# A change to a kernel

A Trainium2 kernel in raw Bass. Each change is traced through the code before it is run; then its result is given, and at the end why.

## The inputs

From the reference program:

~~~python
kernel_name = 'mk_metaformer_d2_conv_nhwc768_r4_6e9143'
~~~

The reference program's inputs, by name, type and shape:

~~~text
x: float32 [8, 16, 16, 192]
L0_conv_w_qkv: float32 [576, 192]
L0_conv_b_qkv: float32 [576]
L0_conv_w_proj: float32 [192, 192]
L0_conv_b_proj: float32 [192]
L0_ffn_Wg: float32 [32, 192]
L0_ffn_e_bias: float32 [32]
L0_ffn_W_gate_up: float32 [32, 192, 928]
L0_ffn_W_down: float32 [32, 464, 192]
L0_ffn_Wsg: float32 [192, 928]
L0_ffn_Wsu: float32 [192, 928]
L0_ffn_Wsd: float32 [928, 192]
L1_conv_Wq: float32 [192, 192]
L1_conv_bq: float32 [192]
L1_conv_Wk: float32 [192, 192]
L1_conv_bk: float32 [192]
L1_conv_Wv: float32 [192, 192]
L1_conv_bv: float32 [192]
L1_conv_Wo: float32 [192, 192]
L1_conv_bo: float32 [192]
L1_ffn_norm1_w: float32 [192]
L1_ffn_w_qkv: float32 [192, 288]
L1_ffn_w_out: float32 [192, 192]
L1_ffn_norm2_w: float32 [192]
L1_ffn_w_router: float32 [192, 16]
L1_ffn_w_gate_up: float32 [16, 192, 768]
L1_ffn_w_down: float32 [16, 384, 192]
~~~

## The kernel

This version passes the check below. Parts that the changes do not touch are left out, as marked.

~~~python
from contextlib import ExitStack
import numpy as np
import concourse.bass as bass
from concourse import mybir
P = 128
B, IMG, C = 8, 16, 192
NT = B * IMG * IMG // P
TOK = NT * P
NH, HD = 12, 16
WIN = 7
KC, KP, KH = 2, C // 2, C - P
E0, I0, IS0, TOP0, CAP = 32, 464, 928, 6, 48
SLOT = 64
NPAIR = E0 // 2
DC0 = 4
DP0 = I0 // DC0
SC = IS0 // DP0
# ... lines 18 to 35 left out
CF = {}
CB = {}
def _lay(table, items):
    at = 0
# ... lines 40 to 47 left out
def constants():
# ... lines 49 to 51 left out
    def put(arr, table, name, val):
        at, n = table[name]
# ... lines 54 to 96 left out
        self.last_of_tile = {}
        for t, width, k0, kw, pieces, mask in kinds:
# ... lines 99 to 102 left out
        self.batches = []
# ... lines 104 to 107 left out
        self.batch_of = {u: b for b, us in enumerate(self.batches) for u in us}
        self.by_dve = (self.n + 1) // 2
        self.by_act = self.n // 2
NEIGH = Attention([(0, 2, 0, KW0, [(0, P, 0), (P, KW0 - P, 1)], ("mask_n", 0)),
                   (1, 2, 2 * P - KW0, KW0, [(0, KW0 - P, 2), (KW0 - P, P, 1)], ("mask_n", 2 * KW0))])
WINDOW = Attention([(0, 4, 0, P, [(0, P, 0)], ("mask_w", 0)),
                    (1, 4, P, P, [(0, P, 1)], ("mask_w", 0))])
CAUSAL = Attention([(0, 4, 0, P, [(0, P, 0)], ("mask_c0", 0)),
# ... lines 116 to 118 left out
def build(nc, d, out):
    ctx = ExitStack()
    with ctx:
# ... lines 122 to 127 left out
        def cst(name):
            at, n = CF[name]
            return cf[:, at:at + n]
        def cstb(name, off=0, n=None):
            at, m = CB[name]
            return cb[:, at + off:at + off + (n if n is not None else m - off)]
# ... lines 134 to 139 left out
        wqkv = sb("wqkv", [KP, KC, 3 * C])
        wproj = sb("wproj", [KP, KC, C])
# ... lines 142 to 150 left out
        R = sb("R", [P, E1 * (GU1 + DN1)])
# ... lines 152 to 154 left out
        def carve(words, at_end):
            if at_end:
                high[0] -= words
                start = high[0]
            else:
                start = low[0]
                low[0] += words
            assert low[0] <= high[0], (low, high)
            return R[:, start:start + words]
# ... lines 164 to 167 left out
        wsd = carve(SC * C, False).rearrange("p (c f) -> p c f", c=SC)
# ... lines 169 to 174 left out
        xn = carve(2 * C, True).rearrange("p (t c) -> p t c", t=2)
        xnT_all = carve(KC * 2 * P, True).rearrange("p (k t) -> p k t", k=KC)
        xnT = xnT_all[0:KP, :, :]
        qk_parts = carve(4 * NH * P // 2, True).bitcast(BF16).rearrange("p (r s e) -> p r s e", s=8, e=HD)
        qkT = carve(2 * NH * P, True).bitcast(BF16).rearrange("p (h t) -> p h t", h=2 * NH)
        v_sb = carve(3 * NH * HV, True).rearrange("p (v h e) -> p v h e", v=3, h=NH)
        probs = carve(3 * 512, True).rearrange("p (b k) -> p b k", b=3)
        probsT = carve(4 * 512, True).rearrange("p (b k) -> p b k", b=4)
# ... lines 183 to 188 stand in the diff
                  .rearrange("p (e s) -> p e s", e=E0) for t in range(2)]
        hT_words = carve(SC * 2 * P, True)
        hT = hT_words[0:DP0, :].rearrange("p (c t) -> p c t", c=SC)
        comb_s = hT_words.bitcast(BF16).rearrange("p (t j k) -> p t j k", t=2, j=NPAIR)
        neg_max = sb("neg_max", [P, 4, 4])
        rden = sb("rden", [P, 2, NH])
# ... lines 195 to 199 left out
        sig = sb("sig", [P, 2, E0])
# ... lines 201 to 203 left out
        mask = sb("mask", [P, 2, E0])
        mask_b = sb("mask_b", [P, 2, E0], BF16)
        before0 = sb("before0", [P, E0], BF16)
        tokinfo = sb("tokinfo", [P, 2, 3], BF16)
        wsum = sb("wsum", [P, 2, 2])
        pos = sb("pos", [P, 2, E0])
# ... lines 210 to 213 left out
        scratch = sb("scratch", [P, 16])
# ... lines 215 to 240 left out
        place_i = sb("place_i", [P, 2], I32)
        places = sb("places", [P, NSORT])
        place_f = sb("place_f", [P, 2])
        tile_n = sb("tile_n", [P, NSORT])
# ... lines 245 to 251 stand in the diff
        sorted_x = nc.dram_tensor("sorted_x", [NSORT * P, ROW1], F32)
        token_y = nc.dram_tensor("token_y", [2 * TOK + 2 * P, C], F32)
        rows0_t = rows0[:, :].rearrange("(i t p) c -> i p t c", t=2, p=P)
        S = {}
        def s(name):
            if name not in S:
                S[name] = sem(name)
            return S[name]
        def per_image(a, name):
            return {"scores": a.n, "max": a.n, "exp": a.n, "pt": a.n, "pv": 2 * NB, "pta": a.by_act, "ptd": a.by_dve,
                    "read": 2, "norm": 2, "ot": 2, "den": 2, "qkT": 4 if a is CAUSAL else 6, "qkTa": 3,
                    "qkTd": 1 if a is CAUSAL else 3, "qkv": 2 if a is CAUSAL else 3,
                    "v": 0 if a is CAUSAL else 1}.get(name, 1)
        def psem(name):
            return s(f"att_{name}")
        def count(a, name, i, k):
# ... lines 268 to 270 left out
            before = B * per_image(NEIGH, name) + (per_image(WINDOW, name) if a is CAUSAL else 0)
            return i * turn + (before + k)
        def await_(eng, a, name, i, k):
            eng.wait_ge(psem(name), count(a, name, i, k))
# ... lines 275 to 312 left out
        def k_ap(a, h, k0, kw):
            return qkT[:, NH + (h // REP if a is CAUSAL else h), k0:k0 + kw]
        def v_ap(a, h, vt):
            return v_causal[:, vt, h // REP, :] if a is CAUSAL else v_sb[:, vt, h, :]
        def piece_cols(pieces, width):
# ... lines 318 to 326 stand in the diff
                q, k = q[1:], k[1:]
            return order
        def run(steps):
            for step in steps:
                step()
        def split_qk(a, i, link):
            nq, nk = 2 * NH, 2 * qk_rows(a, 0)[2]
# ... lines 334 to 339 left out
            def first():
                await_(nc.vector, a, "read", i, 2)
                if a is WINDOW and not isinstance(i, int):
                    await_(nc.vector, CAUSAL, "qkT", i - 1, per_image(CAUSAL, "qkT"))
                link(nc.vector.tensor_copy(one(2, 0), f))
            def last():
                link.inc(nc.vector.tensor_tensor(one(0, 5), f[:, 0:nq], one(0, 1), ALU.subtract))
                link(nc.vector.tensor_tensor(one(1, 4), f[:, nq:nq + nk], one(1, 1), ALU.subtract))
# ... lines 348 to 351 left out
            def places_k():
                nc.vector.tensor_copy(part(1, 3, 2, 2), part(1, 0).to_broadcast([P, nk, 2, HD]))
                nc.vector.tensor_copy(part(1, 2, 2, 5), part(1, 1).to_broadcast([P, nk, 2, HD]))
                nc.vector.tensor_copy(one(1, 6), one(1, 4)).then_inc(psem("parts"), 1)
            return [first,
# ... lines 357 to 365 stand in the diff
                        row = k0 + h0 - NH + h if is_k else q0 + h0 + h
                        ins = nc.tensor.transpose(bank[:, :].bitcast(BF16)[:, (h * 2 + t) * P:(h * 2 + t + 1) * P],
# ... lines 368 to 386 stand in the diff
                    ins = nc.tensor.matmul(bank[:, g * kw:(g + 1) * kw], q_ap(h, t), k_ap(a, h, k0, kw),
                                           start=False, stop=(g == len(heads) - 1))
                ins.then_inc(psem("scores"), 1)
# ... lines 390 to 395 stand in the diff
                    else:
                        await_(pe, a, "pta", i, u // 2)
                for (c0, _, _), at in piece_cols(pieces, len(heads)):
                    for g in range(len(heads)):
                        ins = nc.tensor.transpose(PT[u % 2][:, at + g * P:at + (g + 1) * P],
                                                  probs[:, u % 3, g * kw + c0:g * kw + c0 + P], ident)
                ins.then_inc(psem("pt"), 1)
            def pv(b):
                us = a.batches[b]
                t, width, pieces = a.groups[us[0]][0], len(a.groups[us[0]][1]), a.groups[us[0]][4]
                if b == 0:
                    await_(pe, a, "qkTa", i, per_image(a, "qkTa"))
                    await_(pe, a, "qkTd", i, per_image(a, "qkTd"))
                if b == 0 and a is not CAUSAL:
                    await_(pe, a, "v", i, 1)
                for u in us:
                    await_(pe, a, "pta" if u % 2 else "ptd", i, u // 2 + 1)
                for k, ((_, _, vt), at) in enumerate(piece_cols(pieces, width)):
                    for u in us:
                        for g, h in enumerate(a.groups[u][1]):
                            j, col = h % 4, (h // 4) * P
                            ins = nc.tensor.matmul(OB[t][j * HV:(j + 1) * HV, col:col + P], v_ap(a, h, vt),
                                                   probsT[:, u % 4, at + g * P:at + (g + 1) * P],
                                                   start=(k == 0), stop=(k == len(pieces) - 1))
                ins.then_inc(psem("pv"), 1)
            def denominators(t):
                await_(pe, a, "ot", i, t + 1)
                for b in range(NB):
                    ins = nc.tensor.transpose(OB[t][:, b * P:(b + 1) * P], oT[:, t, b * P:(b + 1) * P], ident)
                ins.then_inc(psem("den"), 1)
# ... lines 426 to 451 stand in the diff
            _, heads, _, _, pieces, _ = a.groups[u]
            w = len(heads) * P
            if all(n == P for _, n, _ in pieces):
                return copy(probsT[:, u % 4, 0:len(pieces) * w], PT[u % 2][:, 0:len(pieces) * w])
            for (_, n, _), at in piece_cols(pieces, len(heads)):
                ins = copy(probsT[0:n, u % 4, at:at + w], PT[u % 2][0:n, at:at + w])
            return ins
        def attention_dve(dve, a, i, link, between={}):
            def copy_pt(u):
                await_(dve, a, "pt", i, u + 1)
                if u >= 4:
                    await_(dve, a, "pv", i, a.batch_of[u - 4] + 1)
                copies_pt(nc.vector.tensor_copy, a, u).then_inc(psem("ptd"), 1)
            def normalise(t):
                await_(dve, a, "den", i, t + 1)
                ov = OB[t][:, 0:NH * HV].rearrange("p (h e) -> p h e", e=HV)
                link(nc.vector.reciprocal(rden[:, t, :], ov[:, :, HD]))
                nc.vector.tensor_tensor(o_sb[:, t, :].rearrange("p (h e) -> p h e", e=HD), ov[:, :, 0:HD],
                                        rden[:, t, :].unsqueeze(2).to_broadcast([P, NH, HD]), ALU.mult)\
                    .then_inc(psem("norm"), 1)
            for u in range(a.n + 2):
                if u < a.n:
                    _, heads, _, kw, _, _ = a.groups[u]
# ... lines 475 to 493 stand in the diff
            for u in range(a.n + 2):
                if u in before:
                    before[u]()
                if u < a.n:
                    _, heads, _, kw, _, _ = a.groups[u]
                    await_(act, a, "max", i, u + 1)
                    if u >= 3:
# ... lines 501 to 507 stand in the diff
                    v = u - 2
                    await_(act, a, "pt", i, v + 1)
# ... lines 510 to 517 stand in the diff
                .then_inc(psem("oTc"), 1)
        def qk_copies_act(act, a, i):
            def step(n, h0, heads, bank):
                await_(act, a, "qkT", i, n + 1)
                nc.scalar.activation(qkT[:, h0:h0 + heads, :].rearrange("p h t -> p (h t)"),
                                     bank[:, :].bitcast(BF16)[:, 0:heads * 256], ACT.Copy,
                                     scale=float(HD) ** -0.5).then_inc(psem("qkTa"), 1)
            return [lambda n=n, g=g: step(n, *g[1:]) for n, g in enumerate(head_groups(a)) if not g[0]]
        def qk_copies_dve(dve, a, i):
            def step(n, h0, heads, bank):
                await_(dve, a, "qkT", i, n + 1)
                nc.vector.tensor_copy(qkT[:, h0:h0 + heads, :].rearrange("p h t -> p (h t)"),
                                      bank[:, :].bitcast(BF16)[:, 0:heads * 256]).then_inc(psem("qkTd"), 1)
            return [lambda n=n, g=g: step(n, *g[1:]) for n, g in enumerate(head_groups(a)) if g[0]]
        def transpose_rows(rows, first, second):
            nc.tensor.transpose(M0[:, first:first + P], rows[:, 0:P], ident)
            for k in range(2):
                ins = nc.tensor.matmul(M0[half(k), second:second + P], rows[:, P:C], ident, start=True, stop=True)
# ... lines 536 to 565 stand in the diff
            for t, bank in qk_banks(a):
                await_(dve, a, "qkv", i, t + 1)
                nc.vector.tensor_tensor(qk.rearrange("p (s t h) e -> p s t (h e)", s=2, t=2)[:, :, t, :],
                                        bank[:, 0:2 * C].rearrange("p (s n) -> p s n", s=2),
                                        brow[:, 0:2 * C].rearrange("p (s n) -> p s n", s=2), ALU.add)\
                    .then_inc(psem("read"), 1)
            await_(dve, a, "qkv", i, 3)
# ... lines 573 to 579 left out
        def turns(eng, n, body, first=0):
# ... lines 581 to 585 left out
        def image_x(i):
            return x_all[:, bass.ds(2 * i, 2), :]
        def two(psum_cols):
            return psum_cols.rearrange("p (t c) -> p t c", t=2)
# ... lines 590 to 614 left out
        BACK = 4
# ... lines 616 to 618 left out
        def _(sp):
# ... lines 620 to 622 left out
            sp.dma_start(wqkv[:, :, :], chunked(d["L0_conv_w_qkv"])).then_inc(s("wqkv_loaded"), 16)
            sp.dma_start(brow[:, :], d["brow0"]).then_inc(s("wqkv_loaded"), 16)
            sp.dma_start(y0_words[:, 0:NCB], d["cb"]).then_inc(s("cb_loaded"), 16)
            sp.dma_start(wproj[:, :, :], chunked(d["L0_conv_w_proj"])).then_inc(s("wproj_loaded"), 16)
# ... lines 627 to 630 left out
            sp.dma_start(wsd[:, :, :], d["shared_dn"].rearrange("p (c n) -> p c n", c=SC)).then_inc(s("wsd_loaded"), 16)
# ... lines 632 to 637 left out
            for dst, src in ((wqkvf, chunked(d["L1_ffn_w_qkv"])), (wof, chunked(d["L1_ffn_w_out"])),
                             (norm_w, d["norm_w"]), (wr1, chunked(d["L1_ffn_w_router"]))):
                sp.dma_start(dst[:, :, :], src).then_inc(s("wf_loaded"), 16)
# ... lines 641 to 648 left out
            sp.wait_ge(s("a_done"), B + 1)
            for dst, src in ((wqkv, chunked(d["L1_conv_w"])), (wproj, chunked(d["L1_conv_Wo"])), (brow, d["brow1"])):
                sp.dma_start(dst[:, :] if len(dst.shape) == 2 else dst[:, :, :], src).then_inc(s("wc_loaded"), 16)
# ... lines 652 to 660 left out
            sp.wait_ge(s("b_y"), NPAIR // 2)
# ... lines 662 to 674 left out
            for b in range(BACK):
                n0, n1 = b * NT // BACK, (b + 1) * NT // BACK
                for k in range(2):
                    sp.dma_start(y_back[:, k, n0:n1, :], ty[k][:, n0:n1, :]).then_inc(s(f"back{b}"), 16)
# ... lines 679 to 684 left out
        def _(pool):
            def root(link, src, eps):
                link(nc.gpsimd.tensor_tensor(rstd[:, :], src, cst("neg")[:, eps:eps + 2], ALU.add))
                return nc.gpsimd.tensor_tensor(rstd[:, :], rstd[:, :], cst("neg")[:, 0:2], ALU.pow)
# ... lines 689 to 711 left out
            pool.wait_ge(s("b_rows_rest"), 16 * (NPAIR - 2))
# ... lines 713 to 715 left out
            def c_root(link, name, k, src, eps):
                pool.wait_ge(s(name), k)
                root(link, src, eps).then_inc(s("c_rstd"), 1)
# ... lines 719 to 756 left out
            with pool.Fori(0, NSORT // 2) as n:
                pool.wait_ge(s("f_yc"), n + 2)
                nc.gpsimd.tensor_tensor(scratch[:, 9:10], cst("back"), cst("back"), ALU.add).then_inc(s("f_go"), 1)
                for r in range(2):
                    pool.indirect_dma_start(out=token_y[:, :],
                                            out_offset=bass.IndirectOffsetOnAxis(place_i[:, r:r + 1], 0),
                                            in_=y_f[:, r, :], in_offset=None).then_inc(s("f_stored"), 16)
                pool.wait_ge(s("f_go"), n + 1)
        @block.scalar
# ... lines 766 to 778 stand in the diff
                act.wait_ge(s("a_logits"), i + 1)
                nc.scalar.activation(expl[:, :, :], two(M1[:, 0:2 * E0]), ACT.Exp, scale=-1.0).then_inc(s("a_expl"), 1)
                for g in range(GP):
                    act.wait_ge(s("a_gu"), GP * i + g + 1)
                    if g >= 3:
# ... lines 784 to 789 stand in the diff
            def b_rows(jj):
                act.wait_ge(s("b_xT"), jj + 1)
                nc.scalar.activation(xsT[:, :, :, :], M0[:, :].rearrange("p (r k t) -> p r k t", r=2, k=KC),
                                     ACT.Copy).then_inc(s("b_xTc"), 1)
            act.wait_ge(s("b_rows_first"), 16 * 2)
            nc.scalar.activation(xs[:, :, :], slot_rows[:, 0:2, 0:C], ACT.Copy).then_inc(s("b_x"), 1)
            b_rows(0)
            def b_body(jj, more):
                for r in range(2):
                    act.wait_ge(s(f"b_gu{r}"), 2 * jj + 1)
                    nc.scalar.activation(h_sb[:, r, :], (S0, O0)[r][:, 0:I0], ACT.Silu).then_inc(s(f"b_silu{r}"), 1)
# ... lines 801 to 803 left out
                nc.scalar.activation(hTs[0:DP0, 0, :], PT[0][0:DP0, :], ACT.Copy).then_inc(s("b_hTc0"), 1)
            turns(act, NPAIR // 2, b_body)
            def c_copy(k):
                act.wait_ge(s("c_xT"), k)
                copy_pair(xnT).then_inc(s("c_xTc"), 1)
# ... lines 809 to 839 left out
            def f_rows(n):
                act.wait_ge(s("f_xT"), n + 2)
                nc.scalar.activation(xsT[0:KP, :, :, :], M0[0:KP, :].rearrange("p (r k t) -> p r k t", r=2, k=KC),
                                     ACT.Copy).then_inc(s("f_xTc"), 1)
            f_rows(0)
            def f_body(n, more):
# ... lines 846 to 850 left out
                nc.scalar.activation(hTs[:, 0, 0:FF], PT[0][:, 0:FF], ACT.Copy).then_inc(s("f_hTc0"), 1)
# ... lines 852 to 855 left out
        def _(dve):
# ... lines 857 to 868 left out
            for n, (name, by) in enumerate(ahead):
                nc.vector.memset(scratch[:, n + 1:n + 2], 0.0).then_inc(s(name), by)
            def a_norm(link, i, k):
                return (lambda: ln_stats(link, i, s("a_var")),
                        lambda: (dve.wait_ge(s("a_rstd"), k), ln_apply(xn, i).then_inc(s("a_xn"), 1)))
# ... lines 874 to 883 left out
            nc.vector.tensor_copy(empty[:, :, C], cst("place")[:, NT:NT + 2]).then_inc(s("set"), 1)
            dve.wait_ge(s("wqkv_loaded"), 32)
            conv_qkv_dve(dve, NEIGH, brow, 0)
            run(split_qk(NEIGH, 0, link))
            link.end()
            dve.wait_ge(s("set"), 1)
            nc.vector.memset(onehot[0][:, :, :], 0.0)
            nc.vector.memset(onehot[1][:, :, :], 0.0)
            run(qk_copies_dve(dve, NEIGH, 0))
# ... lines 893 to 914 stand in the diff
                ln_apply(row0, i).then_inc(s("a_tn"), 1)
                if more:
                    conv_qkv_dve(dve, NEIGH, brow, i + 1)
                    run(split_qk(NEIGH, i + 1, link))
                dve.wait_ge(s("a_expl"), i + 1)
                if first:
# ... lines 921 to 935 left out
                nc.vector.tensor_copy(mask_b[:, :, :], mask[:, :, :]).then_inc(s("a_mask"), 1)
                link(nc.vector.tensor_tensor(expl[:, :, :], sig[:, :, :], mask[:, :, :], ALU.mult))
                link(nc.vector.tensor_reduce(wsum[:, :, 0], expl[:, :, :], AX, ALU.add))
                link(nc.vector.tensor_scalar(wsum[:, :, 0], wsum[:, :, 0], 1e-20, None, ALU.add))
                link(nc.vector.reciprocal(wsum[:, :, 1], wsum[:, :, 0]))
                for t in range(2):
# ... lines 942 to 961 stand in the diff
                    a_tail(link, i)
                elif not first:
                    link.end()
            a_body(0, True, True)
            turns(dve, B, a_body, first=1)
            nc.vector.scalar_tensor_tensor(ids_f[:, :], ids_acc[:, :, 0], float(P), ids_acc[:, :, 1], ALU.mult, ALU.add)\
# ... lines 968 to 979 left out
            def b_body(jj, more):
# ... lines 981 to 987 left out
                nc.vector.tensor_copy(hTs[0:DP0, 1, :], PT[1][0:DP0, :]).then_inc(s("b_hTc1"), 1)
# ... lines 989 to 993 left out
                nc.vector.memset(scratch[:, 14:15], 0.0).then_inc(s("b_yc"), 1)
# ... lines 995 to 1002 left out
            dve.wait_ge(s("b_rows_rest"), 16 * (NPAIR - 2))
# ... lines 1004 to 1014 left out
            def c_norm(i, k):
                dve.wait_ge(s("c_rstd"), k)
                ln_apply(xn, i).then_inc(s("c_xn"), 1)
# ... lines 1018 to 1025 left out
            def c_body(i, more):
                link = Links(dve, s("c_link"), i, LINKS["C"])
                link.base = link.base + C_FIRST
                await_(dve, WINDOW, "proj", i, 1)
# ... lines 1030 to 1033 left out
                nc.vector.memset(scratch[:, 13:14], 0.0).then_inc(s("c_u"), 1)
# ... lines 1035 to 1041 left out
                rms(0, xn, 4 * i + 3).then_inc(s("c_xn"), 1)
                nq = 15 * HD
                for t, bank in ((0, S0), (1, S1)):
                    await_(dve, CAUSAL, "qkv", i, t + 1)
                    raw = bank[:, 0:nq].rearrange("p (h e) -> p h e", e=HD)
                    q0, k0, nk = qk_rows(CAUSAL, t)
                    for wait, dst, tab in ((link.inc, rope_c, "cos"), (link, rope_s, "sin")):
                        wait(nc.vector.tensor_tensor(dst, raw, cst(tab)[:, t * HD:(t + 1) * HD].unsqueeze(1)
# ... lines 1050 to 1057 left out
                    nc.vector.tensor_copy(v_causal[:, t, :, 0:HD],
                                          bank[:, nq:nq + NKV * HD].rearrange("p (h e) -> p h e", e=HD))\
                        .then_inc(psem("read"), 1)
# ... lines 1061 to 1070 left out
                await_(dve, CAUSAL, "proj", i, 1)
                link(nc.vector.tensor_tensor(u_sb[:, :, :], u_sb[:, :, :], two(M1[:, 0:2 * C]), ALU.add))
                nc.vector.memset(scratch[:, 13:14], 0.0).then_inc(s("c_u"), 1)
# ... lines 1074 to 1167 left out
            def f_body(n, more, first=False):
# ... lines 1169 to 1173 left out
                nc.vector.scalar_tensor_tensor(places[:, bass.ds(2 * n, 2)], place_f[:, :], float(TOK), xf[:, :, C],
                                               ALU.mult, ALU.add).then_inc(s("f_place"), 1)
# ... lines 1176 to 1181 left out
                nc.vector.tensor_copy(hTs[:, 1, 0:FF], PT[1][:, 0:FF]).then_inc(s("f_hTc1"), 1)
# ... lines 1183 to 1188 left out
                nc.vector.tensor_copy(y_f[:, :, :], two(M1[:, 0:2 * C])).then_inc(s("f_yc"), 1)
            f_body(0, True, True)
            turns(dve, NSORT // 2, f_body, first=1)
            for b in range(BACK):
                dve.wait_ge(s(f"back{b}"), 32)
                n0, n1 = b * NT // BACK, (b + 1) * NT // BACK
                for k in range(2):
# ... lines 1196 to 1199 left out
                    if k == 0:
                        dve.wait_ge(s("g_link"), n1)
        @block.tensor
        def _(pe):
            pe.wait_ge(s("cf_loaded"), 16)
# ... lines 1205 to 1217 stand in the diff
            pe.wait_ge(s("shared_loaded"), 16)
# ... lines 1219 to 1229 stand in the diff
                        rows = rows_of(k, 0)
# ... lines 1231 to 1243 stand in the diff
                                rows, at = rows_of(k, part), (2 * g + c) * DP0
                                ins = nc.tensor.matmul(GATE[g % 3][part][0:DP0, c * 256:(c + 1) * 256],
# ... lines 1246 to 1282 stand in the diff
                pe.wait_ge(s("b_x"), jj + 1)
                for r in range(2):
                    ins = transpose_rows(xs[:, r, :], r * 256, r * 256 + P)
                ins.then_inc(s("b_xT"), 1)
            def b_gate_up(jj):
                for r in range(2):
# ... lines 1289 to 1291 left out
                    banks = ((S0, S1), (O0, O1))[r]
# ... lines 1293 to 1329 left out
            pe.wait_ge(s("b_done"), LINKS["B"] * (NPAIR // 2))
            pe.wait_ge(s("wc_loaded"), 16 * 3)
            pe.wait_ge(s("wf_loaded"), 16 * 4)
            def c_comb(i, t):
                pe.wait_ge(s("c_onehot"), 2 * i + t + 1)
                for j in range(NPAIR):
                    for k0, k1 in (((0, 2), (2, 3)) if j == 0 else ((2, 3), (0, 2))):
                        ins = nc.tensor.matmul(COMB[t][:, 0:(k1 - k0) * C], comb_s[:, t, j, :],
                                               y0_all[:, j, k0:k1, :].rearrange("p s c -> p (s c)"),
                                               start=(j == 0 and k0 == 0), stop=(j == NPAIR - 1 and k0 == 0))
                ins.then_inc(s("c_comb"), 1)
            def c_norm(src, k):
                pe.wait_ge(*src)
                transpose_pair(pe, xn).then_inc(s("c_xT"), 1)
                pe.wait_ge(s("c_xTc"), k)
# ... lines 1345 to 1351 stand in the diff
            def c_body(i, more):
                if more:
                    c_comb(i + 1, 0)
                c_norm((s("c_xn"), 2 * i + 2), 3 * i + 2)
                for t, bank in ((0, S0), (1, S1)):
                    for k in range(KC):
                        ins = nc.tensor.matmul(bank[:, 0:18 * HD], xnT[:, k, t * P:(t + 1) * P], wqkvf[:, k, :],
                                               start=(k == 0), stop=(k == KC - 1))
                    ins.then_inc(psem("qkv"), 1)
                if more:
                    c_comb(i + 1, 1)
                transpose_qk(pe, CAUSAL, i)
# ... lines 1364 to 1370 stand in the diff
                project(pe, CAUSAL, wof, i)
                if more:
                    transpose_qk(pe, WINDOW, i + 1)
                pe.wait_ge(s("c_mr"), i + 1)
# ... lines 1375 to 1389 left out
            tri, ones = cstb("tri"), cstb("ones")
# ... lines 1391 to 1393 left out
            nc.tensor.matmul(T1[:, 0:E1], ones, before_all[:, NT, :], start=True, stop=True).then_inc(s("e_pos"), 1)
# ... lines 1395 to 1495 left out
~~~

## The check

Each version is built for the chip and then run in the instruction-level simulator with its race detector on. The run must end, and the outputs must be finite and agree with the reference within bounds. A version can fail by a data race, a semaphore race, a deadlock, NaN or inf, wrong values, a read of memory that it has not written, or a refusal by the build. The simulator fills memory that was never written with NaN and refuses most reads of bytes that still belong to an earlier tile.

## Change 1, to the kernel above

~~~diff
--- before.py
+++ after.py
@@ -183,6 +183,7 @@
         o_sb = carve(2 * C, True).rearrange("p (t c) -> p t c", t=2)
         oT = carve(2 * NB * P, True).rearrange("p (t c) -> p t c", t=2)
         row0 = carve(2 * (C + E0), True).rearrange("p (t c) -> p t c", t=2)
+        headT = carve(KC * 2 * P, True).rearrange("p (k t) -> p k t", k=KC)[0:KP, :, :]
         y0_words = carve(NPAIR * 3 * C // 2, True)
         y0_all = y0_words.bitcast(BF16).rearrange("p (j s c) -> p j s c", j=NPAIR, s=3)
         onehot = [y0_words[:, t * E0 * SLOT // 2:(t + 1) * E0 * SLOT // 2].bitcast(BF16)
@@ -245,7 +246,12 @@
         y_back = R[:, 0:2 * NT * C].rearrange("p (k n c) -> p k n c", k=2, n=NT)
         BK = [ctx.enter_context(nc.psum_tensor(f"bank{j}", [P, 512], F32)) for j in range(8)]
         S0, S1, T0, T1, O0, O1, M0, M1 = BK
-        SCORE, PT, OB, COMB = [S0, S1, M0, M1], [T0, T1], [O0, O1], [T0, M1]
+        PT, OB, COMB = [T0, T1], [O0, O1], [T0, M1]
+        def score_banks(a):
+            return [S0, S1, M0] if a is NEIGH else [S0, S1, M0, M1]
+        def score_bank(a, u):
+            return score_banks(a)[u % len(score_banks(a))]
+        POS, IDS = 2 * C, 2 * C + 2 * E0
         GATE = [(T0, T1), (O0, O1), (S0, S1)]
         GP = SC // 2
         rows0 = nc.dram_tensor("rows0", [TOK, C + E0], F32)
@@ -318,9 +324,10 @@
             order = sorted(range(len(pieces)), key=lambda c: -pieces[c][1])
             return [(pieces[c], k * width * P) for k, c in enumerate(order)]
         def head_groups(a):
-            q = [(False, h, 4, (S0, S1, O0)[n]) for n, h in enumerate(range(0, NH, 4))]
+            qb, kb = ((S0, O0, T0), (S1, O1, T1)) if a is NEIGH else ((S0, S1, O0), (T0, T1, O1))
+            q = [(False, h, 4, qb[n]) for n, h in enumerate(range(0, NH, 4))]
             k = [(True, NH, NKV, T1)] if a is CAUSAL else \
-                [(True, NH + h, 4, (T0, T1, O1)[n]) for n, h in enumerate(range(0, NH, 4))]
+                [(True, NH + h, 4, kb[n]) for n, h in enumerate(range(0, NH, 4))]
             order = []
             while q or k:
                 order += q[:1] + k[:1]
@@ -357,9 +364,10 @@
                     lambda: link(nc.vector.tensor_tensor(f, f, one(2, 0), ALU.subtract)),
                     lambda: link(nc.vector.tensor_copy(one(2, 1), f)),
                     last, places_q, places_k]
-        def transpose_qk(pe, a, i):
+        def transpose_qk(pe, a, i, bank_free=lambda n: None):
             await_(pe, a, "parts", i, 1)
-            for is_k, h0, heads, bank in head_groups(a):
+            for n, (is_k, h0, heads, bank) in enumerate(head_groups(a)):
+                bank_free(n)
                 for h in range(heads):
                     for t in range(2):
                         q0, k0, _ = qk_rows(a, t)
@@ -368,19 +376,22 @@
                                                   qk_parts[:, row, :, :].rearrange("p s e -> p (s e)"), cstb("identb"))
                 ins.then_inc(psem("qkT"), 1)
         def attention_pe(pe, a, i, routed=None, extra={}):
+            late = 4 if a is NEIGH else 3
+            def fill(key):
+                if key in extra:
+                    extra[key]()
             def scores(u):
                 t, heads, k0, kw, _, (mname, moff) = a.groups[u]
-                if u >= 4:
-                    await_(pe, a, "exp", i, u - 3)
-                if u == 2 and a is NEIGH:
-                    pe.wait_ge(s("a_done"), i + 1)
+                banks = len(score_banks(a))
+                if u >= banks:
+                    await_(pe, a, "exp", i, u - banks + 1)
                 if u == 3 and routed is not None:
                     pe.wait_ge(s("c_expl"), routed)
                 if u < 2 or heads[0] % 4 == 0:
                     n = max(heads[0] // 4, u % 2 if u < 2 else 0) + 1
                     await_(pe, a, "qkTa", i, n)
                     await_(pe, a, "qkTd", i, min(n, per_image(a, "qkTd")))
-                bank = SCORE[u % 4]
+                bank = score_bank(a, u)
                 nc.tensor.matmul(bank[:, 0:len(heads) * kw], cstb("identb"), cstb(mname, moff, len(heads) * kw),
                                  start=True, stop=False)
                 for g, h in enumerate(heads):
@@ -390,6 +401,9 @@
             def transposes(u):
                 t, heads, k0, kw, pieces, _ = a.groups[u]
                 await_(pe, a, "exp", i, u + 1)
+                if u == 0 and a is NEIGH:
+                    await_(pe, a, "qkTa", i, per_image(a, "qkTa"))
+                    await_(pe, a, "qkTd", i, per_image(a, "qkTd"))
                 if u >= 2:
                     if u % 2 == 0:
                         await_(pe, a, "ptd", i, u // 2)
@@ -426,26 +440,32 @@
             for u in range(a.n + 3):
                 if u < a.n:
                     scores(u)
-                if u in extra:
-                    extra[u]()
+                fill(u)
                 if 2 <= u < a.n + 2:
                     transposes(u - 2)
-                if u >= 3 and u - 3 == a.batches[a.batch_of[u - 3]][-1]:
-                    pv(a.batch_of[u - 3])
-                if u == a.last_of_tile[0] + 5:
+                fill((u, "transposed"))
+                for b, us in enumerate(a.batches):
+                    if u == min(us[-1] + late, a.n + 2):
+                        pv(b)
+                if u == a.last_of_tile[0] + late + 2:
                     denominators(0)
+            fill("weighted")
             denominators(1)
+            fill("turned")
             for t in range(2):
                 await_(pe, a, "norm", i, t + 1)
                 for k in range(KC):
                     ins = nc.tensor.transpose(M0[0:KP, k * 256 + t * P:k * 256 + (t + 1) * P],
                                               o_sb[:, t, :].rearrange("p (f k) -> p k f", k=KC)[:, k, :], ident)
             ins.then_inc(psem("oT"), 1)
+            fill("normalised")
+        def projected(a):
+            return T0 if a is NEIGH else M1
         def project(pe, a, w, i):
             await_(pe, a, "oTc", i, 1)
             for t in range(2):
                 for k in range(KC):
-                    ins = nc.tensor.matmul(M1[:, t * C:(t + 1) * C], xnT[:, k, t * P:(t + 1) * P], w[:, k, :],
+                    ins = nc.tensor.matmul(projected(a)[:, t * C:(t + 1) * C], xnT[:, k, t * P:(t + 1) * P], w[:, k, :],
                                            start=(k == 0), stop=(k == KC - 1))
             ins.then_inc(psem("proj"), 1)
         def copies_pt(copy, a, u):
@@ -475,19 +495,19 @@
                     await_(dve, a, "scores", i, u + 1)
                     g = len(heads)
                     nc.vector.tensor_reduce(neg_max[:, u % 4, 0:g],
-                                            SCORE[u % 4][:, 0:g * kw].rearrange("p (g k) -> p g k", g=g),
+                                            score_bank(a, u)[:, 0:g * kw].rearrange("p (g k) -> p g k", g=g),
                                             AX, ALU.max, negate=True).then_inc(psem("max"), 1)
                 if 2 <= u < a.n + 2 and u % 2 == 0:
                     copy_pt(u - 2)
                 if u in between:
                     between[u]()
-                if u == a.last_of_tile[0] + 5:
+                if u == a.last_of_tile[0] + (6 if a is NEIGH else 5):
                     normalise(0)
             for u in range(a.n + 2, 12):
                 if u in between:
                     between[u]()
             normalise(1)
-        def attention_act(act, a, i, before={}):
+        def attention_act(act, a, i, before={}, last=lambda: None):
             def gather_o(t):
                 await_(act, a, "pv", i, NB * (t + 1))
                 nc.scalar.activation(oT[:, t, :], OB[t][:, 0:NB * P], ACT.Copy).then_inc(psem("ot"), 1)
@@ -501,7 +521,7 @@
                         await_(act, a, "pt", i, u - 2)
                     for g in range(len(heads)):
                         ins = nc.scalar.activation(probs[:, u % 3, g * kw:(g + 1) * kw],
-                                                   SCORE[u % 4][:, g * kw:(g + 1) * kw], ACT.Exp,
+                                                   score_bank(a, u)[:, g * kw:(g + 1) * kw], ACT.Exp,
                                                    bias=neg_max[:, u % 4, g:g + 1])
                     ins.then_inc(psem("exp"), 1)
                 if u >= 2 and u % 2 == 1:
@@ -510,8 +530,9 @@
                     if v >= 4:
                         await_(act, a, "pv", i, a.batch_of[v - 4] + 1)
                     copies_pt(lambda dst, src: nc.scalar.activation(dst, src, ACT.Copy), a, v).then_inc(psem("pta"), 1)
-                if u == a.last_of_tile[0] + 4:
+                if u == a.last_of_tile[0] + (5 if a is NEIGH else 4):
                     gather_o(0)
+            last()
             gather_o(1)
             await_(act, a, "oT", i, 1)
             nc.scalar.activation(xnT[:, :, :], M0[0:KP, :].rearrange("p (k t) -> p k t", k=KC), ACT.Copy)\
@@ -536,30 +557,31 @@
             return ins
         def rows_of(k, t):
             return slice(0, P) if k == 0 else half(t)
-        def transpose_pair(pe, src):
+        def transpose_pair(pe, src, bank=M0):
             for t in range(2):
                 for k in range(KC):
-                    ins = nc.tensor.transpose(M0[0:KP, k * 256 + t * P:k * 256 + (t + 1) * P],
+                    ins = nc.tensor.transpose(bank[0:KP, k * 256 + t * P:k * 256 + (t + 1) * P],
                                               src[:, t, 0:C].rearrange("p (f k) -> p k f", k=KC)[:, k, :], ident)
             return ins
-        def copy_pair(dst):
-            return nc.scalar.activation(dst[:, :, :], M0[0:KP, :].rearrange("p (k t) -> p k t", k=KC), ACT.Copy)
+        def copy_pair(dst, bank=M0):
+            return nc.scalar.activation(dst[:, :, :], bank[0:KP, :].rearrange("p (k t) -> p k t", k=KC), ACT.Copy)
         def qk_banks(a):
             return enumerate((S0, S1) if a is NEIGH else (T1, M1))
-        def conv_qkv_pe(pe, a, w, i):
+        def conv_qk_pe(pe, a, src, w, i):
             for t, bank in qk_banks(a):
                 for k in range(KC):
-                    ins = nc.tensor.matmul(bank[:, 0:2 * C], xnT[:, k, t * P:(t + 1) * P], w[:, k, 0:2 * C],
+                    ins = nc.tensor.matmul(bank[:, 0:2 * C], src[:, k, t * P:(t + 1) * P], w[:, k, 0:2 * C],
                                            start=(k == 0), stop=(k == KC - 1))
                 ins.then_inc(psem("qkv"), 1)
+        def conv_v_pe(pe, a, src, w, i):
             for t in range(2):
                 for k in range(KC):
-                    ins = nc.tensor.matmul(OB[t][:, 0:C], xnT[:, k, t * P:(t + 1) * P], w[:, k, 2 * C:3 * C],
+                    ins = nc.tensor.matmul(OB[t][:, 0:C], src[:, k, t * P:(t + 1) * P], w[:, k, 2 * C:3 * C],
                                            start=(k == 0), stop=(k == KC - 1))
             if a is NEIGH:
                 n = KW0 - P
                 for k in range(KC):
-                    ins = nc.tensor.matmul(O0[0:n, C:2 * C], xnT[:, k, P - n:P], w[:, k, 2 * C:3 * C],
+                    ins = nc.tensor.matmul(O0[0:n, C:2 * C], src[:, k, P - n:P], w[:, k, 2 * C:3 * C],
                                            start=(k == 0), stop=(k == KC - 1))
             ins.then_inc(psem("qkv"), 1)
         def conv_qkv_dve(dve, a, brow, i):
@@ -766,13 +788,11 @@
         def _(act):
             def a_head(i, k):
                 act.wait_ge(s("a_xT"), k)
-                copy_pair(xnT).then_inc(s("a_xTc"), 1)
+                copy_pair(headT, S0).then_inc(s("a_xTc"), 1)
             a_head(0, 1)
             run(qk_copies_act(act, NEIGH, 0))
             def a_body(i, more):
-                attention_act(act, NEIGH, i)
-                if more:
-                    a_head(i + 1, i + 2)
+                attention_act(act, NEIGH, i, last=lambda: a_head(i + 1, i + 2))
                 act.wait_ge(s("a_tT"), i + 1)
                 nc.scalar.activation(xnT_all[:, :, :], M0[:, :].rearrange("p (k t) -> p k t", k=KC), ACT.Copy)\
                     .then_inc(s("a_tTc"), 1)
@@ -784,6 +804,7 @@
                         act.wait_ge(s("a_h"), GP * i + g - 2)
                     nc.scalar.activation(probs[0:DP0, g % 3, :], GATE[g % 3][0][0:DP0, :], ACT.Silu)\
                         .then_inc(s("a_silu"), 1)
+                nc.scalar.activation(scratch[:, 12:13], cst("neg")[:, 0:1], ACT.Exp)
                 if more:
                     run(qk_copies_act(act, NEIGH, i + 1))
             turns(act, B, a_body)
@@ -893,22 +914,26 @@
             dve.wait_ge(s("x1_loaded"), 16)
             def a_tail(link, i):
                 dve.wait_ge(s("a_shared"), i + 1)
-                link(nc.vector.tensor_tensor(image_x(i), image_x(i), two(M0[:, 0:2 * C]), ALU.add))
+                link(nc.vector.tensor_tensor(image_x(i), image_x(i), two(M1[:, 0:2 * C]), ALU.add))
                 dve.wait_ge(s("a_ids"), i + 1)
                 link(nc.vector.tensor_tensor(ids_acc[:, :, :], ids_acc[:, :, :],
-                                             M1[:, 64:64 + 3 * NPAIR].rearrange("p (j n) -> p j n", n=3), ALU.add))
+                                             M1[:, IDS:IDS + 3 * NPAIR].rearrange("p (j n) -> p j n", n=3), ALU.add))
                 link(nc.vector.tensor_scalar(tokinfo[:, :, 0], tokinfo[:, :, 0], 2.0, None, ALU.add))
                 nc.vector.memset(scratch[:, 15:16], 0.0).then_inc(s("a_done"), 1)
             def a_body(i, more, first=False):
                 link = Links(dve, s("a_link"), i, LINKS["A"])
                 link.base = link.base + (A_FIRST if first else A_FIRST - A_TAIL)
-                between = {} if first else {1: lambda: a_tail(link, i - 1)}
+                between = {}
                 if more:
                     between.update(zip((4, 6), a_norm(link, i + 1, 2 * i + 2)))
+                else:
+                    between[6] = lambda: nc.vector.memset(scratch[:, 11:12], 0.0).then_inc(s("a_xn"), 1)
                 between[8] = lambda: add_bias(link, i)
                 attention_dve(dve, NEIGH, i, link, between)
+                if not first:
+                    a_tail(link, i - 1)
                 await_(dve, NEIGH, "proj", i, 1)
-                link(nc.vector.tensor_tensor(image_x(i), image_x(i), two(M1[:, 0:2 * C]), ALU.add))
+                link(nc.vector.tensor_tensor(image_x(i), image_x(i), two(T0[:, 0:2 * C]), ALU.add))
                 ln_stats(link, i, s("a_var"))
                 dve.wait_ge(s("a_rstd"), 2 * i + (3 if more else 2))
                 dve.wait_ge(s("row_stored"), 16 * i + 16)
@@ -942,20 +967,22 @@
                     ins = nc.vector.tensor_scalar(row0[:, t, C:C + E0], expl[:, t, :], wsum[:, t, 1:2], 2.5,
                                                   ALU.mult, ALU.mult)
                 ins.then_inc(s("a_row"), 1)
+                link(nc.vector.tensor_scalar(sig[:, :, :], mask[:, :, :], -4096.0, 4096.0, ALU.mult, ALU.add))
                 for g in range(GP):
                     dve.wait_ge(s("a_silu"), GP * i + g + 1)
                     nc.vector.tensor_tensor(hT[:, 2 * g:2 * g + 2, :].rearrange("p c t -> p (c t)"), probs[0:DP0, g % 3, :],
                                             GATE[g % 3][1][0:DP0, :], ALU.mult).then_inc(s("a_h"), 1)
+                    if g == 1:
+                        dve.wait_ge(s("a_pos"), i + 1)
+                        link(nc.vector.tensor_tensor(pos[:, :, :], two(M1[:, POS:POS + 2 * E0]), sig[:, :, :], ALU.add))
+                    if g in (1, 2):
+                        t = g - 1
+                        nc.vector.tensor_tensor(onehot[t][:, :, 0:CAP],
+                                                cst("iota_slot").unsqueeze(1).to_broadcast([P, E0, CAP]),
+                                                pos[:, t, :].unsqueeze(2).to_broadcast([P, E0, CAP]), ALU.is_equal)\
+                            .then_inc(s("a_onehot"), 1)
                 if more:
                     run(qk_copies_dve(dve, NEIGH, i + 1))
-                link(nc.vector.tensor_scalar(sig[:, :, :], mask[:, :, :], -4096.0, 4096.0, ALU.mult, ALU.add))
-                dve.wait_ge(s("a_pos"), i + 1)
-                link(nc.vector.tensor_tensor(pos[:, :, :], two(M1[:, 0:2 * E0]), sig[:, :, :], ALU.add))
-                for t in range(2):
-                    ins = nc.vector.tensor_tensor(onehot[t][:, :, 0:CAP],
-                                                  cst("iota_slot").unsqueeze(1).to_broadcast([P, E0, CAP]),
-                                                  pos[:, t, :].unsqueeze(2).to_broadcast([P, E0, CAP]), ALU.is_equal)
-                ins.then_inc(s("a_onehot"), 1)
                 for t in range(2):
                     link(nc.vector.tensor_tensor(before0[:, :], before0[:, :], mask_b[:, t, :], ALU.add))
                 if not more:
@@ -1205,13 +1232,14 @@
             pe.wait_ge(s("wqkv_loaded"), 32)
             def a_head(i):
                 pe.wait_ge(s("a_xn"), i + 1)
-                transpose_pair(pe, xn).then_inc(s("a_xT"), 1)
-                pe.wait_ge(s("a_xTc"), i + 1)
-                conv_qkv_pe(pe, NEIGH, wqkv, i)
+                transpose_pair(pe, xn, S0).then_inc(s("a_xT"), 1)
             a_head(0)
+            pe.wait_ge(s("a_xTc"), 1)
+            conv_qk_pe(pe, NEIGH, headT, wqkv, 0)
+            conv_v_pe(pe, NEIGH, headT, wqkv, 0)
             pe.wait_ge(s("set"), 1)
             transpose_qk(pe, NEIGH, 0)
-            attention_pe(pe, NEIGH, 0)
+            attention_pe(pe, NEIGH, 0, None, {(NEIGH.n, "transposed"): lambda: a_head(1)})
             pe.wait_ge(s("wproj_loaded"), 16)
             project(pe, NEIGH, wproj, 0)
             pe.wait_ge(s("router_loaded"), 16 * 2)
@@ -1219,11 +1247,15 @@
             pe.wait_ge(s("wsd_loaded"), 16)
             def a_body(i, more):
                 if more:
-                    a_head(i + 1)
+                    pe.wait_ge(s("a_xTc"), i + 2)
+                    conv_qk_pe(pe, NEIGH, headT, wqkv, i + 1)
                 pe.wait_ge(s("a_tn"), i + 1)
                 for t in range(2):
                     ins = transpose_rows(row0[:, t, 0:C], t * P, 256 + t * P)
                 ins.then_inc(s("a_tT"), 1)
+                if more:
+                    conv_v_pe(pe, NEIGH, headT, wqkv, i + 1)
+                pe.wait_ge(s("a_done"), i + 1)
                 pe.wait_ge(s("a_tTc"), i + 1)
                 for t in range(2):
                     for k in range(KC):
@@ -1231,13 +1263,7 @@
                         ins = nc.tensor.matmul(M1[:, t * E0:(t + 1) * E0], xnT_all[rows, k, t * P:(t + 1) * P],
                                                wg0[rows, k, :], start=(k == 0), stop=(k == KC - 1))
                 ins.then_inc(s("a_logits"), 1)
-                for g in range(GP):
-                    if g == 1 and more:
-                        await_(pe, NEIGH, "v", i + 1, 1)
-                    if g == 2 and more:
-                        await_(pe, NEIGH, "read", i + 1, 2)
-                    if g >= 3:
-                        pe.wait_ge(s("a_h"), GP * i + g - 2)
+                def gates(g):
                     for k in range(KC):
                         for c in range(2):
                             for part in range(2):
@@ -1246,37 +1272,64 @@
                                                        wsgu[rows, 2 if k else part, at:at + DP0], xnT_all[rows, k, :],
                                                        start=(k == 0 and c == 0), stop=(k == 1 and c == 1))
                     ins.then_inc(s("a_gu"), 1)
-                pe.wait_ge(s("a_mask"), i + 1)
-                tri, ones = cstb("tri"), cstb("ones")
-                nc.tensor.matmul(M1[:, 0:E0], tri, mask_b[:, 0, :], start=True, stop=False)
-                nc.tensor.matmul(M1[:, 0:E0], ones, before0[:, :], start=False, stop=True)
-                nc.tensor.matmul(M1[:, E0:2 * E0], tri, mask_b[:, 1, :], start=True, stop=False)
-                nc.tensor.matmul(M1[:, E0:2 * E0], ones, mask_b[:, 0, :], start=False, stop=False)
-                nc.tensor.matmul(M1[:, E0:2 * E0], ones, before0[:, :], start=False, stop=True)\
-                    .then_inc(s("a_pos"), 1)
-                pe.wait_ge(s("a_h"), GP * i + GP)
-                if more:
-                    transpose_qk(pe, NEIGH, i + 1)
-                def shared_down(t):
-                    for c in range(SC):
-                        ins = nc.tensor.matmul(M0[:, t * C:(t + 1) * C], hT[:, c, t * P:(t + 1) * P], wsd[0:DP0, c, :],
-                                               start=(c == 0), stop=(c == SC - 1))
-                    return ins
-                shared_down(0)
-                def rest():
-                    shared_down(1).then_inc(s("a_shared"), 1)
-                    pe.wait_ge(s("a_onehot"), i + 1)
-                    for j in range(NPAIR):
+                def positions():
+                    pe.wait_ge(s("a_mask"), i + 1)
+                    tri, ones = cstb("tri"), cstb("ones")
+                    at = M1[:, POS:POS + E0]
+                    nc.tensor.matmul(at, tri, mask_b[:, 0, :], start=True, stop=False)
+                    nc.tensor.matmul(at, ones, before0[:, :], start=False, stop=True)
+                    at = M1[:, POS + E0:POS + 2 * E0]
+                    nc.tensor.matmul(at, tri, mask_b[:, 1, :], start=True, stop=False)
+                    nc.tensor.matmul(at, ones, mask_b[:, 0, :], start=False, stop=False)
+                    nc.tensor.matmul(at, ones, before0[:, :], start=False, stop=True).then_inc(s("a_pos"), 1)
+                def slot_ids(j0, j1):
+                    for j in range(j0, j1):
                         for t in range(2):
-                            ins = nc.tensor.matmul(M1[:, 64 + 3 * j:67 + 3 * j],
+                            ins = nc.tensor.matmul(M1[:, IDS + 3 * j:IDS + 3 * j + 3],
                                                    onehot[t][:, 2 * j:2 * j + 2, :].rearrange("p a b -> p (a b)"),
                                                    tokinfo[:, t, :], start=(t == 0), stop=(t == 1))
-                    ins.then_inc(s("a_ids"), 1)
-                if more:
-                    attention_pe(pe, NEIGH, i + 1, None, {1: rest})
-                    project(pe, NEIGH, wproj, i + 1)
-                else:
-                    rest()
+                    if j1 == NPAIR:
+                        ins.then_inc(s("a_ids"), 1)
+                def shared_down(n0, n1):
+                    for n in range(n0, n1):
+                        t, c = divmod(n, SC)
+                        ins = nc.tensor.matmul(M1[:, t * C:(t + 1) * C], hT[:, c, t * P:(t + 1) * P], wsd[0:DP0, c, :],
+                                               start=(c == 0), stop=(c == SC - 1))
+                    if n1 == 2 * SC:
+                        ins.then_inc(s("a_shared"), 1)
+                gates(0)
+                if more:
+                    await_(pe, NEIGH, "v", i + 1, 1)
+                gates(1)
+                positions()
+                if more:
+                    await_(pe, NEIGH, "read", i + 1, 2)
+                gates(2)
+                pe.wait_ge(s("a_h"), GP * i + 1)
+                gates(3)
+                if more:
+                    transpose_qk(pe, NEIGH, i + 1, lambda n: pe.wait_ge(s("a_h"), GP * i + (3, 3, 2, 2, 4, 4)[n]))
+                pe.wait_ge(s("a_onehot"), 2 * i + 2)
+                slot_ids(0, NPAIR // 2)
+                if not more:
+                    pe.wait_ge(s("a_h"), GP * i + GP)
+                    slot_ids(NPAIR // 2, NPAIR)
+                    shared_down(0, 2 * SC)
+                    return
+                n = NEIGH.n
+                attention_pe(pe, NEIGH, i + 1, None, {
+                    0: lambda: slot_ids(NPAIR // 2, NPAIR),
+                    1: lambda: shared_down(0, 4),
+                    (4, "transposed"): lambda: shared_down(4, 5),
+                    (6, "transposed"): lambda: shared_down(5, 6),
+                    (8, "transposed"): lambda: shared_down(6, 7),
+                    (10, "transposed"): lambda: shared_down(7, 8),
+                    (n, "transposed"): lambda: a_head(i + 2),
+                    (n + 1, "transposed"): lambda: shared_down(8, 11),
+                    "weighted": lambda: shared_down(11, 13),
+                    "turned": lambda: shared_down(13, 15),
+                    "normalised": lambda: shared_down(15, 16)})
+                project(pe, NEIGH, wproj, i + 1)
             turns(pe, B, a_body)
             pe.wait_ge(s("a_done"), B + 1)
             def b_rows(jj):
@@ -1345,7 +1398,8 @@
             c_comb(0, 0)
             c_comb(0, 1)
             c_norm((s("c_xn"), 1), 1)
-            conv_qkv_pe(pe, WINDOW, wqkv, 0)
+            conv_qk_pe(pe, WINDOW, xnT, wqkv, 0)
+            conv_v_pe(pe, WINDOW, xnT, wqkv, 0)
             transpose_qk(pe, WINDOW, 0)
             attention_pe(pe, WINDOW, 0)
             project(pe, WINDOW, wproj, 0)
@@ -1364,7 +1418,8 @@
                 def next_qkv():
                     c_norm((s("c_xn"), 2 * i + 3), 3 * i + 3)
                     await_(pe, CAUSAL, "qkTa", i, 3)
-                    conv_qkv_pe(pe, WINDOW, wqkv, i + 1)
+                    conv_qk_pe(pe, WINDOW, xnT, wqkv, i + 1)
+                    conv_v_pe(pe, WINDOW, xnT, wqkv, i + 1)
                 def banks_read():
                     await_(pe, WINDOW, "v", i + 1, 1)
                 attention_pe(pe, CAUSAL, i, None, {1: next_qkv, 2: banks_read} if more else {})
~~~

### Trace

**Step 1. The hunks in order.**
- `headT`: 2·2·128 = 512 fp32 words (2 KiB per partition) carved from `R` above `y0_words`, which moves down.
- `score_banks`: NEIGH uses S0, S1, M0; the others keep four. `POS` = 384, `IDS` = 448 in M1.
- `head_groups`: NEIGH q in S0, O0, T0; k in S1, O1, T1.
- `transpose_qk` gets `bank_free`.
- `attention_pe`: `late` is 4 for NEIGH, fills, exp wait by bank count, the `a_done` wait removed, a full qkTa/qkTd wait before transposes(0), projection in T0.
- DVE and ACT: score banks, normalise(0) at +6, gather_o(0) at +5, `last()`.
- `transpose_pair`/`copy_pair` take a bank; conv is split into qk and v with a source.
- ACT: head copied S0 → `headT` inside attention; dummy Exp into `scratch[:, 12:13]`.
- DVE: `a_tail` after attention and reading M1; T0 read; a_xn memset in the last body; pos and onehot moved into the gate loop; `a_onehot` raised twice per image.
- PE: a_head early, a_body reordered, shared_down in M1 in pieces. WINDOW conv calls are renamed.

**Step 2. M1 columns.** Logits take 0:64, shared_down 0:384, positions 384:448, ids 448:496. All fit in 512.

**Step 3. Does a `start=True` in M1 break an open group?** The Trainium skill's PSUM page says that such a start clears the whole bank's bits in the written quadrants. M1 order in body i is logits, positions, slot_ids(0,8), slot_ids(8,16) at fill 0, then shared_down from fill 1. SC = 928/116 = 8, so pieces 0-4, 4-5, 5-6, 6-7, 7-8, 8-11, 11-13, 13-15, 15-16 cover 16 matmuls, starting at n = 0 and 8. What runs between them writes S0/S1/M0 (scores), T0/T1 (PT), O0/O1, and S0 (a_head). No M1 write falls inside an open sum. Finished ids lose only bits, not data.

**Step 4. M1 readers against PE writes.** Logits(i) now follow `pe.wait_ge(s("a_done"), i + 1)`, and a_tail(i-1) raises that after reading both M1 regions. Body 0 needs 1. The unchanged `a_done` wait for B+1 against B tails implies one initial increment. Positions wait `a_mask`, behind ACT's `a_expl` read. slot_ids wait `a_onehot` 2i+2, behind DVE's POS read. The M1 chain is ordered.

**Step 5. Does moving a_tail deadlock?** DVE runs attention(i), then a_tail(i-1), which waits a_shared i. PE raises that in "normalised" of attention(i), before project(i), and needs norm 2, which DVE has already given. PE's a_done wait comes later, in body i. No cycle. tokinfo is bumped after a_ids and next read after a_done. The tail stays inside the same body, so the body's link total is unchanged.

**Step 6. NEIGH pipeline.** Heads go two per group, so n = 12, with units 0-5 in tile 0; the batch-forming lines are left out, and 2·NB pv increments with four-head batches give pairs. pv(0..5) run at u = 5, 7, 9, 11, 13, min(15,14) = 14. First trips: scores(3) waits exp 1. Middle: copy(4) needs pv 1 from u = 5, before transposes(6) at u = 8 needs that copy; transposes(8) at u = 10 needs copy(6), which needs pv(1) at 7. At the tile change ACT's gather_o(0) at u = 10 needs pv 3, given at PE u = 9. denominators(0) at u = 11 needs that gather, and DVE normalise(0) at u = 11 comes after max(11). End: copy(10) and copy(11) need pv 4, given at u = 11. Nothing stalls.

**Step 7. Can scores or PT overwrite uncopied qk transposes?** scores(0) in S0 waits one copy of each kind, and S0 and S1 are those first two. M0 holds none. T0, T1, O0, O1 are covered by the new `await_(pe, a, "qkTa", i, per_image(a, "qkTa"))` and its qkTd twin before transposes(0); pv comes later.

**Step 8. a_head in S0.** It runs at u = 12 after transposes(10) waits exp 11. S0's last unit is 9, already read by max and exp. conv_qk then writes S0 after `a_xTc`; S1's unit 10 is also consumed. ACT waits a_xT i+2 after its loop, and PE needs only earlier ACT work to reach u = 12. `headT` for i+2 is written after PE has passed conv_v of i+1.

**Step 9. Last image.** Body i = 6 calls a_head(8), waiting a_xn 9. DVE gives 1 initially, bodies 0-6 reach 8, and the memset at between[6] gives 9. ACT's wait is 7+2 = 9. Stale `xn` is finite and the result unused. Body 7 skips the a_xTc wait, yet gates(2) writes S0. Is that read open? ACT copies S0 before gather_o(1) and oTc, and project waits oTc. Ordered.

**Step 10. Gates.** gates(0) writes T0/T1 after a_tn, and DVE read T0's projection before a_tn. conv_v writes O0/O1 after a_tn too, past normalise(1). gates(1) waits `v`; gates(2) waits `read` 2; gates(3) waits a_h 4i+1 for T0/T1. transpose_qk waits (3,3,2,2,4,4) for S0, S1, O0, O1, T0, T1: gate 2 gives 3, gate 1 gives 2, gate 3 gives 4. Every entry matches, and the 4 also completes hT before shared_down. For image 0, O0/O1 need v read; DVE issues that read before split_qk raises `parts`.

**Step 11. Positions before gates(2).** `a_mask` needs expl and earlier DVE work, not gate 2. DVE waits a_pos at g = 1, when PE has issued gates(0), gates(1) and positions. No cycle. onehot(i) is rewritten after a_pos(i), behind slot_ids(i-1) in PE order; before0 and mask_b change only after a_pos.

**Step 12. Remaining items.** M0 unit 2 follows a_tTc; oT in M0 follows the ot 2 wait in `denominators(1)`, hence every exp. DVE writes probs' g = 3 consumer before max(0), so exp(0) cannot overtake it. In the second layer, late = 3 gives the old pv places, and M1 and conv order stay. The dummy Exp reads SBUF constants and writes SBUF. Whether columns 11 and 12 of `scratch` appear in omitted lines, whether other waiters use `a_onehot`, and whether 512 more words satisfy `assert low[0] <= high[0]` cannot be seen.

**Step 13. Weighing.** No printed line yields a fault. The riskiest new access is the long-lived M1 shared sum beside logits and ids, closed by the `a_done` wait before logits and by NEIGH scores leaving M1. S0 in the last body is closed by oTc. The forecast is a pass, with residual risk in unseen space and counts.

Verdict before the run: it passes the check (chance of passing: 80 in 100).

### Result

The version passed the check. It also gave the right result on a Trainium2 chip.

## Why change 1 passed

A near version failed with a data race:

~~~text
PsumBankConflict: PSUM bank conflict (core 0): DVE READ(bank6) and the earlier Activation READ(bank6) both use PSUM bank 6, partitions 0-31, and nothing orders them: the earlier instruction is Activation instruction #94 and engine DVE is only synchronized with Activation instructions through #93.
Prior Instruction I-753 : ACT Activation wait:S[att_oT]>=R[Activation_tmp_750] out=[dt.float32@R_set+32896:[[33792, 96], [1, 512]]] in=[dt.float32@bank6_set:[[512, 96], [1, 512]], 0, 1, 0] func=ActivationFunctionType.Copy  update:S[att_oTc]++1
[cut]
~~~

From that version to this one:

~~~diff
--- before.py
+++ after.py
@@ -915,5 +915,5 @@
             def a_tail(link, i):
                 dve.wait_ge(s("a_shared"), i + 1)
-                link(nc.vector.tensor_tensor(image_x(i), image_x(i), two(M0[:, 0:2 * C]), ALU.add))
+                link(nc.vector.tensor_tensor(image_x(i), image_x(i), two(M1[:, 0:2 * C]), ALU.add))
                 dve.wait_ge(s("a_ids"), i + 1)
                 link(nc.vector.tensor_tensor(ids_acc[:, :, :], ids_acc[:, :, :],
~~~

The place that could most easily break is `a_tail`, now run right after `attention_dve`, before `await_(dve, NEIGH, "proj", i, 1)`. At that point ACT may still be copying `M0` into `xnT` (`wait:S[att_oT]`, `update:S[att_oTc]`). DVE's wait on `a_shared` does not order that copy: PE raises `a_shared` in the `"normalised"` fill, after the `oT` transposes, without waiting for `oTc`.

The near version's `a_tail` read `two(M0[:, 0:2 * C])`. The message shows exactly this pair: DVE READ and Activation READ of bank6, which is `M0`, with DVE synchronized only through Activation #93 and the copy being #94. The sum is also no longer there, since `shared_down` writes `M1`; what values would have followed is not run.

Here the line reads `M1`. ACT's only printed read of `M1` in the first layer is the `expl` Exp, and DVE waited `a_expl` for that image in the preceding body. PE's next write, the logits, stands behind `pe.wait_ge(s("a_done"), i + 1)`, raised at the end of `a_tail`.

The rule, from the Trainium skill's PSUM page and the message, is that two engines may not touch one bank and quadrant unordered, reads against reads included.

The trace in hindsight. The forecast was right. Steps 4 and 5 decided it: the `M1` readers against PE's next writes, and the moved tail. Recounted: SC = 8, so pieces up to 16 cover both halves; pv at 5, 7, 9, 11, 13, 14; a_xn reaches 9; ids end at 448 + 48 = 496.

The trace never compared DVE's moved read with ACT's `oTc` copy of `M0`, the pair the near version hit. Naming `M1` avoids it.

Step 4 infers the initial `a_done` increment, step 6 the batches, and step 10 the image 0 `v` read from left-out lines. The pass settles the doubts on space and semaphore counts in step 12 for the build and simulator; the separate chip run gave the right result.

To carry over. When a PSUM read is moved, here later, from `between[1]` to after the attention, or its producer changes bank, check that the reader names the producer's bank, and list every other engine's access to that bank around the new place, reads included, with the wait that orders each.
